# A change to a kernel

A Trainium2 kernel in raw Bass. Each change is traced through the code before it is run; then its result is given, and at the end why.

## The inputs

The reference program's inputs, by name, type and shape:

~~~text
dense_ctx: float32 [1024, 16]
ids: int32 [1024, 32]
tbl_0: float32 [12500, 16]
tbl_1: float32 [125000, 16]
tbl_2: float32 [12500, 16]
tbl_3: float32 [12500, 16]
tbl_4: float32 [1000, 16]
tbl_5: float32 [1250, 16]
tbl_6: float32 [1250, 16]
tbl_7: float32 [1250, 16]
tbl_8: float32 [125000, 16]
tbl_9: float32 [1250, 16]
tbl_10: float32 [1250, 16]
tbl_11: float32 [1250, 16]
tbl_12: float32 [1000, 16]
tbl_13: float32 [1000, 16]
tbl_14: float32 [12500, 16]
tbl_15: float32 [1000, 16]
tbl_16: float32 [1000, 16]
tbl_17: float32 [125000, 16]
tbl_18: float32 [1000, 16]
tbl_19: float32 [1000, 16]
tbl_20: float32 [12500, 16]
tbl_21: float32 [12500, 16]
tbl_22: float32 [1250, 16]
tbl_23: float32 [1250, 16]
tbl_24: float32 [1000, 16]
tbl_25: float32 [12500, 16]
tbl_26: float32 [125000, 16]
tbl_27: float32 [12500, 16]
tbl_28: float32 [12500, 16]
tbl_29: float32 [1000, 16]
tbl_30: float32 [1000, 16]
tbl_31: float32 [125000, 16]
W_top1: float32 [208, 512]
b_top1: float32 [512]
W_top2: float32 [512, 256]
b_top2: float32 [256]
W_top3: float32 [256, 1]
L0_rec_W0: float32 [32, 32, 64]
L0_rec_W1: float32 [32, 64, 64]
L0_rec_W2: float32 [32, 64, 64]
~~~

## The kernel

This version passes the check below.

~~~python
from contextlib import ExitStack
import concourse.bass as bass
from concourse import mybir
F32 = mybir.dt.float32
I32 = mybir.dt.int32
ALU = mybir.AluOpType
ACT = mybir.ActivationFunctionType
AX_X = mybir.AxisListType.X
P = 128
BATCH = 1024
FIELDS = 32
DIM = 16
HK = 64
LAYERS = 3
THREADS = 2
ROWS = 32
COLS = ROWS * DIM
UNITS = BATCH // (THREADS * ROWS)
TILES = BATCH // P
STEPS = FIELDS // 2
B_GATHER = P // FIELDS
GATHERS = ROWS // B_GATHER
Q = P // FIELDS
Q_APART = STEPS // 2
KEPT = 2 * FIELDS + Q_APART
BLOCK = 4
BLOCKS = STEPS // BLOCK
FIRST_STEP = {1: 0, 2: 2 * BLOCK}
DOUBLES = STEPS // 2
AHEAD = 2
SUM_TILES = 4
L0_STEPS = SUM_TILES + 1
DVE_RING = 10
WARM_UP = 16
UNIT_SLOTS = 2 * STEPS + L0_STEPS
DELTA = 16
L2_SLOT = STEPS + L0_STEPS
LEAD = 5
H1, H2 = 512, 256
REST = HK + DIM
MLP_CHUNKS = ((0, 512), (512, 384), (896, 128))
MLP_PARTS = [(layer, j) for layer, width in ((1, H1), (2, H2)) for j in range(width // P)] + [(3, 0)]
MLP_LOADS = 16 * 6
def begin(c, j):
    return DELTA * c + UNIT_SLOTS * j
def sum_slot(c, j):
    if j < 0:
        return begin(c, 0) - 6
    return begin(c, j) + (4 if j > 0 else (20, 10)[c])
def l0_slot(c, j):
    if j < 0:
        return begin(c, 0) - L0_STEPS
    return begin(c, j) + (26 if (c, j) == (0, 0) else STEPS)
def evac0_slot(c, j):
    if j < 0:
        return begin(c, 0) - 0.2
    return begin(c, j) + (32 if (c, j) == (0, 0) else 29)
def pool_doubles(c, j, layer):
    if j == 0 and layer == 1:
        return ()
    if j + AHEAD >= UNITS:
        return {1: (3, 6), 2: (3, 7)}[layer]
    return {1: (6,), 2: ((3, 7), (5,))[c]}[layer]
def by_pool(c, j, layer, i):
    return i // 2 in pool_doubles(c, j, layer)
def dve_positions(c, j, layer):
    return [i for i in range(STEPS) if not by_pool(c, j, layer, i)]
def dve_before(c, j, layer, i=0):
    whole = sum(len(dve_positions(c, n, l)) for n in range(j) for l in (1, 2))
    if layer == 2:
        whole += len(dve_positions(c, j, 1))
    return whole + sum(n < i for n in dve_positions(c, j, layer))
def pool_before(c, j, layer, i=0):
    whole = sum(len(pool_doubles(c, n, l)) for n in range(j) for l in (1, 2))
    if layer == 2:
        whole += len(pool_doubles(c, j, 1))
    return whole + sum(2 * d < i for d in pool_doubles(c, j, layer))
def dve_groups(c, j, layer):
    return [(i, 2) for i in range(0, STEPS, 2) if not by_pool(c, j, layer, i)]
def in_order(works):
    return [work[1:] for work in sorted(works, key=lambda work: work[0])]
def units():
    return [(c, j) for j in range(UNITS) for c in range(THREADS)]
def pe_order():
    works = []
    for c, j in [(c, -1) for c in range(THREADS)] + units():
        at = begin(c, j)
        if j >= 0:
            works += [(at + i, "step", c, j, 1, i) for i in range(STEPS)]
            works += [(at + L2_SLOT + i, "step", c, j, 2, i) for i in range(STEPS)]
        if j + 1 < UNITS:
            works.append((sum_slot(c, j) + 0.5, "sums", c, j + 1, 0, 0))
            works += [(l0_slot(c, j) + i, "layer0", c, j + 1, 0, i) for i in range(L0_STEPS)]
    for n, first in enumerate((begin(0, UNITS - 1) + STEPS, begin(1, UNITS - 1) + STEPS, begin(1, UNITS) + 1)):
        works += [(first + 1.5 * i + 0.7, "mlp", n, i, 0, 0) for i in range(len(MLP_PARTS))]
    return in_order(works)
def z_slot(layer, tile):
    j = 2 * tile + 1
    return {0: evac0_slot(1, j - 1) + 4, 1: begin(1, j) + STEPS + 5, 2: begin(1, j + 1) + 2}[layer]
def act_order():
    works = []
    for c, j in [(c, -1) for c in range(THREADS)] + units():
        at = begin(c, j)
        if j >= 0:
            works.append((at + STEPS, "finish", 1, c, j))
            works.append((at + UNIT_SLOTS, "finish", 2, c, j))
        if j + 1 < UNITS:
            works.append((sum_slot(c, j) + 1.5, "squares", 0, c, j + 1))
            works.append((evac0_slot(c, j), "finish", 0, c, j + 1))
    works += [(z_slot(layer, tile) + 1, "place", layer, tile, 0) for layer in range(LAYERS) for tile in range(TILES)]
    for n, first in enumerate((begin(0, UNITS - 1) + STEPS, begin(1, UNITS - 1) + STEPS, begin(1, UNITS) + 3.5)):
        works += [(first + 1.5 * i + 1.7, "mlp", n, i, 0) for i in range(len(MLP_PARTS))]
    return in_order(works)
def dve_order():
    works = []
    for c, j in units():
        at = begin(c, j)
        works += [(at + i - LEAD, "product", c, j, 1, i, width) for i, width in dve_groups(c, j, 1)]
        works += [(max(at + L2_SLOT + i - LEAD, at + STEPS + 2.5 + i / 100), "product", c, j, 2, i, width)
                  for i, width in dve_groups(c, j, 2)]
    works += [(z_slot(layer, tile), "sum", layer, tile, 0, 0, 0) for layer in range(LAYERS) for tile in range(TILES)]
    return in_order(works)
def pool_order():
    works = []
    for c, j in units():
        at = begin(c, j)
        works += [(at + 2 * d - 5, "product", c, j, 1, d) for d in pool_doubles(c, j, 1)]
        works += [(at + max(L2_SLOT + 2 * d - 5, 20), "product", c, j, 2, d) for d in pool_doubles(c, j, 2)]
        if j + AHEAD < UNITS:
            works += [(at - 3 + 3.7 * e, "gather", c, j + AHEAD, 0, e) for e in range(GATHERS)]
    return in_order(works)
def sp_order():
    works = []
    for c, j in units():
        at = begin(c, j)
        if j + 1 < UNITS:
            works.append((at + 22, "block", c, j + 1, 2))
            works.append((at + 26, "block", c, j + 1, 3))
        if j + 2 < UNITS:
            works.append((at + 28, "stage", c, j + 2, 0))
            works.append((at + 30, "block", c, j + 2, 0))
            works.append((at + 34, "block", c, j + 2, 1))
    works.append((begin(1, UNITS - 2) + UNIT_SLOTS, "mlp", 0, 0, 0))
    return in_order(works)
def cin_tower(nc, dense_ctx, ids, base, table, w_top1, b_top1, w_top2, b_top2, w_top3,
              w0_ab, w0_ba, w0_diag, in_pair, of_field, w1, w2, ident, out):
    with ExitStack() as ctx:
        def sb(name, shape, dt=F32):
            return ctx.enter_context(nc.sbuf_tensor(name, shape, dt))
        def psum(name, shape):
            return ctx.enter_context(nc.psum_tensor(name, shape, F32))
        def sem(name):
            return ctx.enter_context(nc.semaphore(name))
        def sems(name):
            return [sem(f"{name}{c}") for c in range(THREADS)]
        x0_rows = nc.dram_tensor("x0_rows", (THREADS * UNITS * KEPT, COLS), F32, kind="Internal").ap()
        x0_wide = sb("x0_wide", [P, THREADS, 6, BLOCK * COLS])
        dve_ring = sb("dve_ring", [P, THREADS, DVE_RING, COLS])
        pool_ring = sb("pool_ring", [P, THREADS, 2, COLS])
        gathered = sb("gathered", [P, THREADS, 2, GATHERS * DIM])
        pair_squares = sb("pair_squares", [P, THREADS, SUM_TILES, COLS])
        own_squares = sb("own_squares", [P, THREADS, COLS])
        x_sb = sb("x_sb", [P, 2, THREADS, COLS])
        layer_out = sb("layer_out", [P, LAYERS, 2, COLS])
        z_half = sb("z_half", [P, LAYERS, 2, ROWS])
        features = sb("features", [P, 2, BATCH])
        w0_sb = sb("w0_sb", [P, SUM_TILES, HK])
        w0d_sb = sb("w0d_sb", [P, HK])
        in_pair_sb = sb("in_pair_sb", [P, P])
        w_sb = [sb(f"w_sb{l}", [P, STEPS, HK]) for l in (1, 2)]
        ident_sb = sb("ident_sb", [P, P])
        idx = sb("idx", [P, THREADS * UNITS, GATHERS], I32)
        base_sb = sb("base_sb", [P, GATHERS], I32)
        acc = [psum(f"acc{i}", [P, COLS]) for i in range(2)]
        sums_ps = psum("sums_ps", [P, 2, COLS])
        x_ps = psum("x_ps", [P, 4, COLS])
        BANK = {(2, 0): 0, (1, 1): 1, (2, 1): 2, (1, 0): 3}
        w0b_sb = pool_ring[:, 0, 0, 0:SUM_TILES * HK].rearrange("p (t k) -> p t k", k=HK)
        of_field_sb = pool_ring[:, 0, 1, :].rearrange("p (t n) -> p t n", n=P)
        dense = pool_ring[:, 1, 0, 0:TILES * DIM].rearrange("p (t f) -> p t f", f=DIM)
        free0 = x0_wide[:, 0, 0:2, :].rearrange("p a n -> p (a n)")
        taken = [0]
        def mlp(n, rows=P):
            taken[0] += n
            return free0[0:rows, taken[0] - n:taken[0]]
        wt1 = mlp(2 * H1).rearrange("p (c j) -> p c j", c=2)
        wt2 = mlp(H1 // P * H2).rearrange("p (c j) -> p c j", j=H2)
        wt3 = mlp(H2 // P)
        b1 = mlp(H1 // P)
        b2 = mlp(H2 // P)
        y_sb = mlp(BATCH, 1)
        h1 = x0_wide[:, 1, 0:2, :].rearrange("p a (c n) -> p (a c) n", n=BATCH)
        h2 = pair_squares[:, 0].rearrange("p (c s) n -> p c (s n)", c=H2 // P)
        mlp_banks = [sums_ps[:, 0, :], sums_ps[:, 1, :], x_ps[:, BANK[1, 0], :]]
        weights = sem("weights")
        weights_b = sem("weights_b")
        w0_added = sem("w0_added")
        w0_halved = sem("w0_halved")
        w0_summed = sem("w0_summed")
        idx_loaded = sem("idx_loaded")
        idx_made = sem("idx_made")
        rows_gathered = [sems(f"rows_gathered{h}_") for h in range(2)]
        x0_staged = sems("x0_staged")
        near_loaded = sems("near_loaded")
        x0_loaded = [sems(f"x0_loaded{i}_") for i in range(6)]
        sums_made = sem("sums_made")
        squares_made = sem("squares_made")
        dve_made = sems("dve_made")
        dve_used = sems("dve_used")
        pool_made = sems("pool_made")
        pool_used = sems("pool_used")
        layer0_done = sems("layer0_done")
        x_ps_made = {l: sems(f"x_ps_made{l}_") for l in (1, 2)}
        x_sb_made = {l: sems(f"x_sb_made{l}_") for l in (1, 2)}
        out_made = [sems(f"out_made{l}_") for l in range(LAYERS)]
        z_half_made = [sem(f"z_half_made{l}") for l in range(LAYERS)]
        z_made = [sem(f"z_made{l}") for l in range(LAYERS)]
        dense_loaded = sem("dense_loaded")
        mlp_loaded = sem("mlp_loaded")
        dense_turned = sem("dense_turned")
        dense_made = sem("dense_made")
        mlp_done = sem("mlp_done")
        hidden_made = sem("hidden_made")
        y_written = sem("y_written")
        def block_slot(j, block):
            return 2 * (j % 2) + block if block < 2 else 2 + block
        def block_loads(j, block):
            return 16 * (j + 1 if block >= 2 else j // 2 + 1)
        def wait_block(eng, c, j, block):
            eng.wait_ge(x0_loaded[block_slot(j, block)][c], block_loads(j, block))
        def wait_first_step(eng, c, j):
            eng.wait_ge(near_loaded[c], 16 * (j + 1))
        def wait_layer(eng, layer, c, j):
            if layer == 0:
                eng.wait_ge(layer0_done[c], j + 1)
            elif by_pool(c, j, layer, STEPS - 1):
                eng.wait_ge(pool_used[c], pool_before(c, j, layer, STEPS))
            else:
                eng.wait_ge(dve_used[c], dve_before(c, j, layer, STEPS))
        def step_at(layer, i):
            return (FIRST_STEP[layer] + i) % STEPS
        def x0_step(c, j, layer, i, width=1):
            t = step_at(layer, i)
            return x0_wide[:, c, block_slot(j, t // BLOCK), (t % BLOCK) * COLS:(t % BLOCK + width) * COLS]
        def sum_number(c, j):
            return THREADS * j + c
        def sum_banks(c, j):
            if (c, j) == (1, 0):
                return BANK[1, 1]
            return BANK[2, 0] if c == 0 and j != 1 else BANK[2, 1]
        def out_half(c):
            return slice(c * HK, (c + 1) * HK)
        def mlp_number(n, i):
            return len(MLP_PARTS) * n + i
        block = ctx.enter_context(nc.Block())
        @block.sync
        def _(sp):
            def rows_of(c, j):
                return x0_rows[(THREADS * j + c) * KEPT:(THREADS * j + c + 1) * KEPT, :]
            def stage(c, j):
                sp.wait_ge(rows_gathered[j % 2][c], 16 * GATHERS * (j // 2 + 1))
                rows, wide = rows_of(c, j), GATHERS * DIM
                sp.dma_start(bass.AP(rows.tensor, rows.offset, [[wide, P], [FIELDS * COLS, 2], [1, wide]]),
                             gathered[:, c, j % 2, :].unsqueeze(1).broadcast_to([P, 2, wide])).then_inc(x0_staged[c], 16)
                again = Q_APART * B_GATHER
                sp.dma_start(bass.AP(rows.tensor, rows.offset + 2 * FIELDS * COLS, [[wide, again], [1, wide]]),
                             gathered[0:again, c, j % 2, :]).then_inc(x0_staged[c], 16)
            def load_steps(c, j, t, n, done):
                rows = rows_of(c, j)
                src = bass.AP(rows.tensor, rows.offset + t * COLS,
                              [[COLS, FIELDS], [Q_APART * COLS, Q], [1, n * COLS]])
                sp.dma_start(x0_step(c, j, 1, t, n), src).then_inc(done, 16)
            def load_block(c, j, blk):
                if blk == 0:
                    load_steps(c, j, 0, 1, near_loaded[c])
                    load_steps(c, j, 1, BLOCK - 1, x0_loaded[block_slot(j, 0)][c])
                else:
                    load_steps(c, j, blk * BLOCK, BLOCK, x0_loaded[block_slot(j, blk)][c])
            def block_read(c, j, blk):
                last = (BLOCK * blk - FIRST_STEP[2]) % STEPS + BLOCK
                sp.wait_ge(dve_made[c], dve_before(c, j, 2, last))
                if pool_before(c, j, 2, last):
                    sp.wait_ge(pool_made[c], pool_before(c, j, 2, last))
            sp.dma_start(idx[:], ids).then_inc(idx_loaded, 16)
            sp.dma_start(base_sb[:], base).then_inc(idx_loaded, 16)
            sp.dma_start(dense, dense_ctx.rearrange("(t p) f -> p t f", p=P)).then_inc(dense_loaded, 16)
            sp.dma_start(ident_sb[:], ident).then_inc(weights, 16)
            sp.dma_start(w0_sb[:], w0_ab).then_inc(weights_b, 16)
            sp.dma_start(w0b_sb, w0_ba).then_inc(weights_b, 16)
            sp.dma_start(of_field_sb, of_field).then_inc(weights, 16)
            sp.dma_start(w0d_sb[:], w0_diag).then_inc(weights, 16)
            sp.dma_start(in_pair_sb[:], in_pair).then_inc(weights, 16)
            sp.dma_start(w_sb[0][:], w1).then_inc(weights, 16)
            sp.dma_start(w_sb[1][:], w2).then_inc(weights, 16)
            for j in range(2):
                for c in range(THREADS):
                    stage(c, j)
                    sp.wait_ge(x0_staged[c], 32 * (j + 1))
                    for blk in range(BLOCKS if j == 0 else 2):
                        load_block(c, j, blk)
            for work, c, j, blk in in_order_of_sp:
                if work == "stage":
                    stage(c, j)
                elif work == "block":
                    if blk < 2:
                        block_read(c, j - 2, blk)
                        if blk == 0:
                            sp.wait_ge(x0_staged[c], 32 * (j + 1))
                    else:
                        block_read(c, j - 1, blk)
                    load_block(c, j, blk)
                else:
                    for thread in range(THREADS):
                        block_read(thread, UNITS - 2, 1)
                    sp.dma_start(wt1[:, 0, :], w_top1[0:P, :]).then_inc(mlp_loaded, 16)
                    sp.dma_start(wt1[0:REST, 1, :], w_top1[P:, :]).then_inc(mlp_loaded, 16)
                    sp.dma_start(wt2, w_top2.rearrange("(c p) j -> p c j", p=P)).then_inc(mlp_loaded, 16)
                    sp.dma_start(wt3, w_top3).then_inc(mlp_loaded, 16)
                    sp.dma_start(b1, b_top1).then_inc(mlp_loaded, 16)
                    sp.dma_start(b2, b_top2).then_inc(mlp_loaded, 16)
            for n, (first, rows) in enumerate(MLP_CHUNKS):
                sp.wait_ge(hidden_made, mlp_number(n + 1, 0))
                sp.dma_start(out[first:first + rows, :].rearrange("n a -> a n"),
                             y_sb[:, first:first + rows]).then_inc(y_written, 16)
            sp.wait_ge(y_written, 16 * len(MLP_CHUNKS))
        @block.gpsimd
        def _(pool):
            def gather(c, j, e):
                if e == 0 and j >= 2:
                    pool.wait_ge(x0_staged[c], 32 * (j - 1))
                unit = THREADS * j + c
                pool.indirect_dma_start(
                    gathered[:, c, j % 2, e * DIM:(e + 1) * DIM], None, table,
                    bass.IndirectOffsetOnAxis(ap=idx[:, unit, e:e + 1], axis=0)).then_inc(rows_gathered[j % 2][c], 16)
            def product(c, j, layer, d):
                if d == pool_doubles(c, j, layer)[0]:
                    pool.wait_ge(x_sb_made[layer][c], 2 * (j + 1))
                if layer == 1:
                    wait_block(pool, c, j, 2 * d // BLOCK)
                n = pool_before(c, j, layer, 2 * d)
                if n:
                    pool.wait_ge(pool_used[c], n)
                nc.gpsimd.tensor_tensor(
                    pool_ring[:, c], x0_step(c, j, layer, 2 * d, 2).rearrange("p (s n) -> p s n", n=COLS),
                    x_sb[:, layer - 1, c, :].unsqueeze(1).broadcast_to([P, 2, COLS]),
                    ALU.mult).then_inc(pool_made[c], 1)
            pool.wait_ge(idx_loaded, 32)
            nc.gpsimd.tensor_tensor(idx[:, 0, :], idx[:, 0, :], base_sb[:], ALU.add).then_inc(idx_made, 1)
            pool.wait_ge(idx_made, 1)
            for e in range(GATHERS):
                gather(0, 0, e)
            rest = base_sb[:].unsqueeze(1).broadcast_to([P, THREADS * UNITS - 1, GATHERS])
            nc.gpsimd.tensor_tensor(idx[:, 1:, :], idx[:, 1:, :], rest, ALU.add).then_inc(idx_made, 1)
            pool.wait_ge(idx_made, 2)
            for c, j in ((1, 0), (0, 1), (1, 1)):
                for e in range(GATHERS):
                    gather(c, j, e)
            pool.wait_ge(w0_summed, 1)
            for work, c, j, layer, i in in_order_of_pool:
                if work == "gather":
                    gather(c, j, i)
                else:
                    product(c, j, layer, i)
        @block.scalar
        def _(act):
            def squares(c, j):
                n = sum_number(c, j)
                act.wait_ge(sums_made, 4 * (n + 1))
                bank = sum_banks(c, j)
                nc.scalar.activation(pair_squares[:, c, 0:2, :], x_ps[:, bank:bank + 2, :],
                                     ACT.Square).then_inc(squares_made, 1)
                nc.scalar.activation(pair_squares[:, c, 2:4, :], sums_ps[:], ACT.Square).then_inc(squares_made, 1)
                wait_first_step(act, c, j)
                nc.scalar.activation(own_squares[:, c, :], x0_step(c, j, 1, 0), ACT.Square,
                                     scale=Q ** -0.5).then_inc(squares_made, 1)
            def finish(layer, c, j):
                a, h, tile = acc[j % 2], j % 2, j // 2
                wait_layer(act, layer, c, j)
                if layer == 0 and c == 0 and j > 0:
                    act.wait_ge(squares_made, 3 * sum_number(1, j) + 1)
                if layer == 0 and c == 1 and 0 < j < UNITS - 1:
                    act.wait_ge(squares_made, 3 * sum_number(0, j + 1) + 1)
                if layer == 1 and j < UNITS - 1 and (c, j) != (0, 0):
                    act.wait_ge(squares_made, 3 * sum_number(c, j + 1) + 1)
                if layer < 2:
                    for half in range(2):
                        nc.scalar.activation(x_ps[out_half(half), BANK[layer + 1, c], :], a[out_half(c), :],
                                             ACT.Relu).then_inc(x_ps_made[layer + 1][c], 1)
                if tile > 0:
                    act.wait_ge(z_half_made[layer], tile)
                nc.scalar.activation(layer_out[out_half(c), layer, h, :], a[out_half(c), :],
                                     ACT.Relu).then_inc(out_made[layer][c], 1)
                if layer < 2:
                    act.wait_ge(out_made[layer][c], j + 1)
                    for half in range(2):
                        nc.scalar.copy(x_sb[out_half(half), layer, c, :],
                                       layer_out[out_half(c), layer, h, :]).then_inc(x_sb_made[layer + 1][c], 1)
            def place(layer, tile):
                act.wait_ge(z_half_made[layer], tile + 1)
                rows = slice(HK, P) if layer == 1 else slice(0, HK)
                to = features[rows, layer // 2, tile * P:(tile + 1) * P].rearrange("k (h c r) -> k h c r", h=2, c=2)
                for c in range(THREADS):
                    nc.scalar.copy(to[:, :, c, :], z_half[out_half(c), layer, :, :]).then_inc(z_made[layer], 1)
            def hidden(n, i):
                (layer, j), (first, rows) = MLP_PARTS[i], MLP_CHUNKS[n]
                act.wait_ge(mlp_done, mlp_number(n, i) + 1)
                bank = mlp_banks[mlp_number(n, i) % len(mlp_banks)]
                if layer == 3:
                    nc.scalar.copy(y_sb[:, first:first + rows], bank[0:1, 0:rows]).then_inc(hidden_made, 1)
                else:
                    bias, dst = ((b1, h1), (b2, h2))[layer - 1]
                    nc.scalar.activation(dst[:, j, first:first + rows], bank[:, 0:rows], ACT.Relu,
                                         bias=bias[:, j:j + 1]).then_inc(hidden_made, 1)
            act.wait_ge(w0_added, 1)
            nc.scalar.mul(w0_sb[:], w0_sb[:], 0.5).then_inc(w0_halved, 1)
            act.wait_ge(dense_turned, 1)
            for h in range(2):
                nc.scalar.copy(features[HK:REST, 1, h * COLS:(h + 1) * COLS], sums_ps[0:DIM, h, :]).then_inc(dense_made, 1)
            for work, *at in in_order_of_act:
                if work == "squares":
                    squares(*at[1:])
                elif work == "finish":
                    finish(*at)
                elif work == "place":
                    place(*at[:2])
                else:
                    hidden(*at[:2])
        @block.vector
        def _(dve):
            def product(c, j, layer, i, width):
                if i == dve_groups(c, j, layer)[0][0]:
                    dve.wait_ge(x_ps_made[layer][c], 2 * (j + 1))
                if layer == 1 and (i % BLOCK == 0 or by_pool(c, j, layer, i - 1)):
                    wait_block(dve, c, j, i // BLOCK)
                    if i == 0:
                        wait_first_step(dve, c, j)
                n = dve_before(c, j, layer, i)
                if n + width > DVE_RING:
                    dve.wait_ge(dve_used[c], n + width - DVE_RING)
                slot = n % DVE_RING
                nc.vector.tensor_tensor(
                    dve_ring[:, c, slot:slot + width, :],
                    x0_step(c, j, layer, i, width).rearrange("p (s n) -> p s n", n=COLS),
                    x_ps[:, BANK[layer, c], :].unsqueeze(1).broadcast_to([P, width, COLS]),
                    ALU.mult).then_inc(dve_made[c], width)
            def sum_over_d(layer, tile):
                for c in range(THREADS):
                    dve.wait_ge(out_made[layer][c], 2 * tile + 2)
                if tile > 0:
                    dve.wait_ge(z_made[layer], 2 * tile)
                nc.vector.tensor_reduce(z_half[:, layer].rearrange("p h r -> p (h r)"),
                                        layer_out[:, layer].rearrange("p h (r d) -> p (h r) d", d=DIM),
                                        AX_X, ALU.add).then_inc(z_half_made[layer], 1)
            dve.wait_ge(weights_b, 32)
            nc.vector.tensor_tensor(w0_sb[:], w0_sb[:], w0b_sb, ALU.add).then_inc(w0_added, 1)
            dve.wait_ge(dense_made, 2)
            dve.wait_ge(w0_summed, 1)
            nc.vector.tensor_tensor(w0d_sb[:], w0d_sb[:], sums_ps[:, 0, 0:HK], ALU.subtract).then_inc(w0_added, 1)
            for work, c, j, layer, i, width in in_order_of_dve:
                if work == "product":
                    product(c, j, layer, i, width)
                else:
                    sum_over_d(c, j)
        @block.tensor
        def _(pe):
            def sums(c, j):
                n = sum_number(c, j)
                wait_first_step(pe, c, j)
                if n:
                    pe.wait_ge(squares_made, 3 * n)
                if c == 0 and j > 1:
                    pe.wait_ge(dve_made[0], dve_before(0, j - 1, 1))
                    pe.wait_ge(dve_made[1], dve_before(1, j - 2, 2))
                if c == 1 and j > 0 or (c, j) == (0, 1):
                    pe.wait_ge(dve_made[0], dve_before(0, j - 1, 2))
                    if j > 1:
                        pe.wait_ge(dve_made[1], dve_before(1, j - 1, 1))
                bank = sum_banks(c, j)
                for q in range(SUM_TILES):
                    to = x_ps[:, bank + q, :] if q < 2 else sums_ps[:, q - 2, :]
                    rows = slice(q * FIELDS, (q + 1) * FIELDS)
                    nc.tensor.matmul(to, in_pair_sb[rows, :], x0_step(c, j, 1, 0)[rows, :],
                                     start=True, stop=True).then_inc(sums_made, 1)
            def layer0(c, j, i):
                a = acc[j % 2][out_half(c), :]
                if i == 0:
                    if j > 1:
                        pe.wait_ge(out_made[2][c], j - 1)
                    pe.wait_ge(squares_made, 3 * sum_number(c, j) + 1)
                if i >= 2:
                    pe.wait_ge(squares_made, 3 * sum_number(c, j) + (2 if i < SUM_TILES else 3))
                if i < SUM_TILES:
                    nc.tensor.matmul(a, w0_sb[:, i, :], pair_squares[:, c, i, :], start=(i == 0), stop=False)
                else:
                    nc.tensor.matmul(a, w0d_sb[:], own_squares[:, c, :],
                                     start=False, stop=True).then_inc(layer0_done[c], 1)
            def step(c, j, layer, i):
                a = acc[j % 2][out_half(c), :]
                if i == 0:
                    pe.wait_ge(out_made[layer - 1][c], j + 1)
                w = w_sb[layer - 1][:, step_at(layer, i), :]
                first, last = i == 0, i == STEPS - 1
                if by_pool(c, j, layer, i):
                    if i % 2 == 0:
                        pe.wait_ge(pool_made[c], pool_before(c, j, layer, i) + 1)
                    done = nc.tensor.matmul(a, w, pool_ring[:, c, i % 2, :], start=first, stop=last)
                    if i % 2:
                        done.then_inc(pool_used[c], 1)
                else:
                    at, width = [group for group in dve_groups(c, j, layer) if group[0] <= i][-1]
                    n = dve_before(c, j, layer, at)
                    if i == at:
                        pe.wait_ge(dve_made[c], n + width)
                    done = nc.tensor.matmul(a, w, dve_ring[:, c, n % DVE_RING + i - at, :], start=first, stop=last)
                    if i == at + width - 1:
                        done.then_inc(dve_used[c], width)
            def mlp_product(n, i):
                (layer, j), (first, rows) = MLP_PARTS[i], MLP_CHUNKS[n]
                number, cols = mlp_number(n, i), slice(first, first + rows)
                bank, out_cols = mlp_banks[number % len(mlp_banks)][:, 0:rows], slice(j * P, (j + 1) * P)
                if number == 0:
                    pe.wait_ge(mlp_loaded, MLP_LOADS)
                    pe.wait_ge(squares_made, 3 * THREADS * UNITS)
                    pe.wait_ge(dve_made[0], dve_before(0, UNITS - 1, 2))
                if i == 0:
                    for l in range(LAYERS):
                        pe.wait_ge(z_made[l], 2 * (first + rows) // P)
                if number >= len(mlp_banks):
                    pe.wait_ge(hidden_made, number - len(mlp_banks) + 1)
                if layer == 1:
                    nc.tensor.matmul(bank, wt1[:, 0, out_cols], features[:, 0, cols], start=True, stop=False)
                    last = nc.tensor.matmul(bank, wt1[0:REST, 1, out_cols], features[0:REST, 1, cols],
                                            start=False, stop=True)
                elif layer == 2:
                    for k in range(H1 // P):
                        if j == 0:
                            pe.wait_ge(hidden_made, mlp_number(n, MLP_PARTS.index((1, k))) + 1)
                        last = nc.tensor.matmul(bank, wt2[:, k, out_cols], h1[:, k, cols],
                                                start=(k == 0), stop=(k == H1 // P - 1))
                else:
                    for k in range(H2 // P):
                        pe.wait_ge(hidden_made, mlp_number(n, MLP_PARTS.index((2, k))) + 1)
                        last = nc.tensor.matmul(bank[0:1, :], wt3[:, k:k + 1], h2[:, k, cols],
                                                start=(k == 0), stop=(k == H2 // P - 1))
                last.then_inc(mlp_done, 1)
            pe.wait_ge(dense_loaded, 16)
            pe.wait_ge(weights, 16 * 6)
            for t in range(TILES):
                last = nc.tensor.matmul(sums_ps[0:DIM, t // 4, t % 4 * P:(t % 4 + 1) * P],
                                        dense[:, t, :], ident_sb[:], start=True, stop=True)
            last.then_inc(dense_turned, 1)
            pe.wait_ge(w0_halved, 1)
            pe.wait_ge(dense_made, 2)
            for t in range(SUM_TILES):
                last = nc.tensor.matmul(sums_ps[:, 0, 0:HK], of_field_sb[:, t, :], w0_sb[:, t, :],
                                        start=(t == 0), stop=(t == SUM_TILES - 1))
            last.then_inc(w0_summed, 1)
            pe.wait_ge(rows_gathered[0][0], 16 * GATHERS)
            for _ in range(WARM_UP):
                nc.tensor.matmul(acc[1][:, 0:P], ident_sb[:], ident_sb[:], start=True, stop=True)
            pe.wait_ge(w0_added, 2)
            for work, *at in in_order_of_pe:
                if work == "sums":
                    sums(*at[:2])
                elif work == "layer0":
                    layer0(at[0], at[1], at[3])
                elif work == "step":
                    step(*at)
                else:
                    mlp_product(*at[:2])
in_order_of_pe, in_order_of_act, in_order_of_dve = pe_order(), act_order(), dve_order()
in_order_of_pool, in_order_of_sp = pool_order(), sp_order()
def kernel(**inputs):
    import numpy as np
    import concourse.bacc as bacc
    from concourse.bass_utils import run_bass_kernel_spmd
    w0 = np.asarray(inputs["L0_rec_W0"])
    p, step = np.meshgrid(np.arange(P), np.arange(STEPS), indexing="ij")
    field_at = (p // Q + step + Q_APART * (p % Q)) % FIELDS
    field = field_at[:, 0]
    a, b = np.triu_indices(FIELDS, 1)
    slot = np.arange(len(a))
    arrays = {"w0_diag": w0[field, field], "ident": np.eye(P, dtype=np.float32)}
    for name, values in (("w0_ab", w0[a, b]), ("w0_ba", w0[b, a])):
        tiles = np.zeros((P, SUM_TILES, HK), np.float32)
        tiles[slot % P, slot // P] = values
        arrays[name] = tiles
    arrays["of_field"] = np.zeros((P, SUM_TILES, P), np.float32)
    arrays["of_field"][slot % P, slot // P] = (a[:, None] == field) | (b[:, None] == field)
    arrays["in_pair"] = np.concatenate([arrays["of_field"][:, q, q * FIELDS:(q + 1) * FIELDS].T for q in range(Q)])
    for name in ("b_top1", "b_top2", "W_top3"):
        arrays[name] = np.asarray(inputs[name]).reshape(-1, P).T
    for name in ["dense_ctx", "W_top1", "W_top2"]:
        arrays[name] = np.asarray(inputs[name])
    tables = [np.asarray(inputs[f"tbl_{f}"]) for f in range(FIELDS)]
    arrays["table"] = np.concatenate(tables)
    starts = np.concatenate([[0], np.cumsum([len(rows) for rows in tables])[:-1]]).astype(np.int32)
    arrays["base"] = np.repeat(np.repeat(starts, B_GATHER)[:, None], GATHERS, axis=1)
    ids = np.asarray(inputs["ids"]).reshape(THREADS * UNITS, B_GATHER, GATHERS, FIELDS)
    arrays["ids"] = ids.transpose(3, 1, 0, 2).reshape(P, THREADS * UNITS, GATHERS)
    for layer in (1, 2):
        arrays[f"w{layer}"] = np.asarray(inputs[f"L0_rec_W{layer}"])[field_at, p % HK]
    nc = bacc.Bacc("TRN2", target_bir_lowering=False, num_devices=1)
    ap, feed = {}, {}
    for name, value in arrays.items():
        feed[f"in_{name}"] = np.ascontiguousarray(value)
        ap[name] = nc.dram_tensor(f"in_{name}", value.shape, mybir.dt.from_np(value.dtype), kind="ExternalInput").ap()
    out = nc.dram_tensor("out_y", (BATCH, 1), F32, kind="ExternalOutput").ap()
    cin_tower(nc, ap["dense_ctx"], ap["ids"], ap["base"], ap["table"], ap["W_top1"], ap["b_top1"],
              ap["W_top2"], ap["b_top2"], ap["W_top3"], ap["w0_ab"], ap["w0_ba"], ap["w0_diag"], ap["in_pair"], ap["of_field"],
              ap["w1"], ap["w2"], ap["ident"], out)
    result = run_bass_kernel_spmd(nc, [feed], core_ids=[0])
    return result.results[0]["out_y"]
~~~

## The check

Each version is built for the chip and then run in the instruction-level simulator with its race detector on. The run must end, and the outputs must be finite and agree with the reference within bounds. A version can fail by a data race, a semaphore race, a deadlock, NaN or inf, wrong values, a read of memory that it has not written, or a refusal by the build. The simulator fills memory that was never written with NaN and refuses most reads of bytes that still belong to an earlier tile.

## Change 1, to the kernel above

~~~diff
--- before.py
+++ after.py
@@ -39,7 +39,8 @@
 H1, H2 = 512, 256
 REST = HK + DIM
 MLP_CHUNKS = ((0, 512), (512, 384), (896, 128))
-MLP_PARTS = [(layer, j) for layer, width in ((1, H1), (2, H2)) for j in range(width // P)] + [(3, 0)]
+MLP_PARTS = [(layer, j) for layer, width in ((1, H1), (2, H2)) for j in range(width // HK)] + [(3, 0)]
+MLP_STEPS = {1: 2, 2: H1 // P, 3: H2 // P}
 MLP_LOADS = 16 * 6
 def begin(c, j):
     return DELTA * c + UNIT_SLOTS * j
@@ -77,6 +78,29 @@
     return whole + sum(2 * d < i for d in pool_doubles(c, j, layer))
 def dve_groups(c, j, layer):
     return [(i, 2) for i in range(0, STEPS, 2) if not by_pool(c, j, layer, i)]
+def mlp_plan():
+    first = [begin(c, UNITS - 1) + STEPS for c in range(THREADS)]
+    last = [begin(c, UNITS) for c in range(THREADS)]
+    layer1, layer2 = range(H1 // HK), range(H1 // HK, (H1 + H2) // HK)
+    end = len(MLP_PARTS) - 1
+    runs = [(0, first[0], [(0, i) for i in layer1[0:2]]),
+            (1, first[1], [(0, i) for i in layer1[2:4]]),
+            (0, last[0], [(0, i) for i in layer1[4:8]] + [(0, i) for i in layer2[0:2]]),
+            (0, last[1], [(0, layer2[2])] + [(1, i) for i in layer1[0::2]] + [(2, i) for i in layer1[0::2]]
+             + [(1, i) for i in layer2[0::2]] + [(0, end)] + [(2, i) for i in layer2[0::2]] + [(1, end), (2, end)]),
+            (1, last[1], [(0, layer2[3])] + [(1, i) for i in layer1[1::2]] + [(2, i) for i in layer1[1::2]]
+             + [(1, i) for i in layer2[1::2]] + [(2, i) for i in layer2[1::2]])]
+    plan = []
+    for half, at, parts in runs:
+        for n, i in parts:
+            steps = MLP_STEPS[MLP_PARTS[i][0]]
+            one = MLP_CHUNKS[n][1] / COLS
+            plan.append((at, one, half, n, i))
+            at += steps * one
+    return sorted(plan)
+def mlp_done_order():
+    ends = [(at + one * (MLP_STEPS[MLP_PARTS[i][0]] - 1), at, n, i, half) for at, one, half, n, i in mlp_plan()]
+    return [(end + 1.2, n, i, half) for end, at, n, i, half in sorted(ends)]
 def in_order(works):
     return [work[1:] for work in sorted(works, key=lambda work: work[0])]
 def units():
@@ -91,8 +115,8 @@
         if j + 1 < UNITS:
             works.append((sum_slot(c, j) + 0.5, "sums", c, j + 1, 0, 0))
             works += [(l0_slot(c, j) + i, "layer0", c, j + 1, 0, i) for i in range(L0_STEPS)]
-    for n, first in enumerate((begin(0, UNITS - 1) + STEPS, begin(1, UNITS - 1) + STEPS, begin(1, UNITS) + 1)):
-        works += [(first + 1.5 * i + 0.7, "mlp", n, i, 0, 0) for i in range(len(MLP_PARTS))]
+    for number, (at, one, half, n, i) in enumerate(mlp_plan()):
+        works += [(at + one * k, "mlp", number, half, n, i, k) for k in range(MLP_STEPS[MLP_PARTS[i][0]])]
     return in_order(works)
 def z_slot(layer, tile):
     j = 2 * tile + 1
@@ -108,8 +132,7 @@
             works.append((sum_slot(c, j) + 1.5, "squares", 0, c, j + 1))
             works.append((evac0_slot(c, j), "finish", 0, c, j + 1))
     works += [(z_slot(layer, tile) + 1, "place", layer, tile, 0) for layer in range(LAYERS) for tile in range(TILES)]
-    for n, first in enumerate((begin(0, UNITS - 1) + STEPS, begin(1, UNITS - 1) + STEPS, begin(1, UNITS) + 3.5)):
-        works += [(first + 1.5 * i + 1.7, "mlp", n, i, 0) for i in range(len(MLP_PARTS))]
+    works += [(at, "mlp", half, n, i) for at, n, i, half in mlp_done_order()]
     return in_order(works)
 def dve_order():
     works = []
@@ -140,7 +163,7 @@
             works.append((at + 28, "stage", c, j + 2, 0))
             works.append((at + 30, "block", c, j + 2, 0))
             works.append((at + 34, "block", c, j + 2, 1))
-    works.append((begin(1, UNITS - 2) + UNIT_SLOTS, "mlp", 0, 0, 0))
+    works.append((begin(0, UNITS - 1) + 1, "mlp", 0, 0, 0))
     return in_order(works)
 def cin_tower(nc, dense_ctx, ids, base, table, w_top1, b_top1, w_top2, b_top2, w_top3,
               w0_ab, w0_ba, w0_diag, in_pair, of_field, w1, w2, ident, out):
@@ -186,12 +209,18 @@
         wt1 = mlp(2 * H1).rearrange("p (c j) -> p c j", c=2)
         wt2 = mlp(H1 // P * H2).rearrange("p (c j) -> p c j", j=H2)
         wt3 = mlp(H2 // P)
-        b1 = mlp(H1 // P)
-        b2 = mlp(H2 // P)
+        b1 = mlp(H1 // HK)
+        b2 = mlp(H2 // HK)
         y_sb = mlp(BATCH, 1)
         h1 = x0_wide[:, 1, 0:2, :].rearrange("p a (c n) -> p (a c) n", n=BATCH)
         h2 = pair_squares[:, 0].rearrange("p (c s) n -> p c (s n)", c=H2 // P)
-        mlp_banks = [sums_ps[:, 0, :], sums_ps[:, 1, :], x_ps[:, BANK[1, 0], :]]
+        mlp_banks = [sums_ps[:, 0, :], sums_ps[:, 1, :], x_ps[:, BANK[1, 0], :], x_ps[:, BANK[2, 0], :]]
+        mlp_starts = [(n, i) for _, _, _, n, i in mlp_plan()]
+        mlp_ends = [(n, i) for _, n, i, _ in mlp_done_order()]
+        def mlp_bank(n, i):
+            return mlp_banks[mlp_starts.index((n, i)) % len(mlp_banks)]
+        def mlp_count(n, i):
+            return mlp_ends.index((n, i)) + 1
         weights = sem("weights")
         weights_b = sem("weights_b")
         w0_added = sem("w0_added")
@@ -250,8 +279,6 @@
             return BANK[2, 0] if c == 0 and j != 1 else BANK[2, 1]
         def out_half(c):
             return slice(c * HK, (c + 1) * HK)
-        def mlp_number(n, i):
-            return len(MLP_PARTS) * n + i
         block = ctx.enter_context(nc.Block())
         @block.sync
         def _(sp):
@@ -310,8 +337,7 @@
                         block_read(c, j - 1, blk)
                     load_block(c, j, blk)
                 else:
-                    for thread in range(THREADS):
-                        block_read(thread, UNITS - 2, 1)
+                    block_read(0, UNITS - 2, 1)
                     sp.dma_start(wt1[:, 0, :], w_top1[0:P, :]).then_inc(mlp_loaded, 16)
                     sp.dma_start(wt1[0:REST, 1, :], w_top1[P:, :]).then_inc(mlp_loaded, 16)
                     sp.dma_start(wt2, w_top2.rearrange("(c p) j -> p c j", p=P)).then_inc(mlp_loaded, 16)
@@ -319,7 +345,7 @@
                     sp.dma_start(b1, b_top1).then_inc(mlp_loaded, 16)
                     sp.dma_start(b2, b_top2).then_inc(mlp_loaded, 16)
             for n, (first, rows) in enumerate(MLP_CHUNKS):
-                sp.wait_ge(hidden_made, mlp_number(n + 1, 0))
+                sp.wait_ge(hidden_made, mlp_count(n, len(MLP_PARTS) - 1))
                 sp.dma_start(out[first:first + rows, :].rearrange("n a -> a n"),
                              y_sb[:, first:first + rows]).then_inc(y_written, 16)
             sp.wait_ge(y_written, 16 * len(MLP_CHUNKS))
@@ -401,16 +427,16 @@
                 to = features[rows, layer // 2, tile * P:(tile + 1) * P].rearrange("k (h c r) -> k h c r", h=2, c=2)
                 for c in range(THREADS):
                     nc.scalar.copy(to[:, :, c, :], z_half[out_half(c), layer, :, :]).then_inc(z_made[layer], 1)
-            def hidden(n, i):
+            def hidden(half, n, i):
                 (layer, j), (first, rows) = MLP_PARTS[i], MLP_CHUNKS[n]
-                act.wait_ge(mlp_done, mlp_number(n, i) + 1)
-                bank = mlp_banks[mlp_number(n, i) % len(mlp_banks)]
+                act.wait_ge(mlp_done, mlp_count(n, i))
+                bank = mlp_bank(n, i)
                 if layer == 3:
                     nc.scalar.copy(y_sb[:, first:first + rows], bank[0:1, 0:rows]).then_inc(hidden_made, 1)
                 else:
                     bias, dst = ((b1, h1), (b2, h2))[layer - 1]
-                    nc.scalar.activation(dst[:, j, first:first + rows], bank[:, 0:rows], ACT.Relu,
-                                         bias=bias[:, j:j + 1]).then_inc(hidden_made, 1)
+                    nc.scalar.activation(dst[out_half(j % 2), j // 2, first:first + rows], bank[out_half(half), 0:rows],
+                                         ACT.Relu, bias=bias[out_half(half), j:j + 1]).then_inc(hidden_made, 1)
             act.wait_ge(w0_added, 1)
             nc.scalar.mul(w0_sb[:], w0_sb[:], 0.5).then_inc(w0_halved, 1)
             act.wait_ge(dense_turned, 1)
@@ -424,7 +450,7 @@
                 elif work == "place":
                     place(*at[:2])
                 else:
-                    hidden(*at[:2])
+                    hidden(*at)
         @block.vector
         def _(dve):
             def product(c, j, layer, i, width):
@@ -514,35 +540,37 @@
                     done = nc.tensor.matmul(a, w, dve_ring[:, c, n % DVE_RING + i - at, :], start=first, stop=last)
                     if i == at + width - 1:
                         done.then_inc(dve_used[c], width)
-            def mlp_product(n, i):
+            def mlp_step(number, half, n, i, k):
                 (layer, j), (first, rows) = MLP_PARTS[i], MLP_CHUNKS[n]
-                number, cols = mlp_number(n, i), slice(first, first + rows)
-                bank, out_cols = mlp_banks[number % len(mlp_banks)][:, 0:rows], slice(j * P, (j + 1) * P)
-                if number == 0:
+                cols, w_cols = slice(first, first + rows), slice(j * HK, (j + 1) * HK)
+                bank = mlp_bank(n, i)[out_half(half), 0:rows]
+                if number == 0 and k == 0:
                     pe.wait_ge(mlp_loaded, MLP_LOADS)
                     pe.wait_ge(squares_made, 3 * THREADS * UNITS)
+                    pe.wait_ge(dve_made[1], dve_before(1, UNITS - 2, 2, STEPS))
+                    pe.wait_ge(pool_made[1], pool_before(1, UNITS - 2, 2, STEPS))
                     pe.wait_ge(dve_made[0], dve_before(0, UNITS - 1, 2))
-                if i == 0:
-                    for l in range(LAYERS):
-                        pe.wait_ge(z_made[l], 2 * (first + rows) // P)
-                if number >= len(mlp_banks):
-                    pe.wait_ge(hidden_made, number - len(mlp_banks) + 1)
+                if number == len(mlp_banks) - 1 and k == 0:
+                    pe.wait_ge(dve_made[0], dve_before(0, UNITS - 1, 2, STEPS))
+                if number >= len(mlp_banks) and k == 0:
+                    pe.wait_ge(hidden_made, mlp_count(*mlp_starts[number - len(mlp_banks)]))
                 if layer == 1:
-                    nc.tensor.matmul(bank, wt1[:, 0, out_cols], features[:, 0, cols], start=True, stop=False)
-                    last = nc.tensor.matmul(bank, wt1[0:REST, 1, out_cols], features[0:REST, 1, cols],
-                                            start=False, stop=True)
+                    if k == 0:
+                        for l in range(LAYERS):
+                            pe.wait_ge(z_made[l], 2 * (first + rows) // P)
+                    rows_in = slice(0, REST if k else P)
+                    w, x = wt1[rows_in, k, w_cols], features[rows_in, k, cols]
                 elif layer == 2:
-                    for k in range(H1 // P):
-                        if j == 0:
-                            pe.wait_ge(hidden_made, mlp_number(n, MLP_PARTS.index((1, k))) + 1)
-                        last = nc.tensor.matmul(bank, wt2[:, k, out_cols], h1[:, k, cols],
-                                                start=(k == 0), stop=(k == H1 // P - 1))
-                else:
-                    for k in range(H2 // P):
-                        pe.wait_ge(hidden_made, mlp_number(n, MLP_PARTS.index((2, k))) + 1)
-                        last = nc.tensor.matmul(bank[0:1, :], wt3[:, k:k + 1], h2[:, k, cols],
-                                                start=(k == 0), stop=(k == H2 // P - 1))
-                last.then_inc(mlp_done, 1)
+                    for before in (2 * k, 2 * k + 1):
+                        pe.wait_ge(hidden_made, mlp_count(n, MLP_PARTS.index((1, before))))
+                    w, x = wt2[:, k, w_cols], h1[:, k, cols]
+                else:
+                    for before in (2 * k, 2 * k + 1):
+                        pe.wait_ge(hidden_made, mlp_count(n, MLP_PARTS.index((2, before))))
+                    w, x, bank = wt3[:, k:k + 1], h2[:, k, cols], bank[0:1, :]
+                done = nc.tensor.matmul(bank, w, x, start=(k == 0), stop=(k == MLP_STEPS[layer] - 1))
+                if k == MLP_STEPS[layer] - 1:
+                    done.then_inc(mlp_done, 1)
             pe.wait_ge(dense_loaded, 16)
             pe.wait_ge(weights, 16 * 6)
             for t in range(TILES):
@@ -567,7 +595,7 @@
                 elif work == "step":
                     step(*at)
                 else:
-                    mlp_product(*at[:2])
+                    mlp_step(*at)
 in_order_of_pe, in_order_of_act, in_order_of_dve = pe_order(), act_order(), dve_order()
 in_order_of_pool, in_order_of_sp = pool_order(), sp_order()
 def kernel(**inputs):
@@ -588,8 +616,9 @@
     arrays["of_field"] = np.zeros((P, SUM_TILES, P), np.float32)
     arrays["of_field"][slot % P, slot // P] = (a[:, None] == field) | (b[:, None] == field)
     arrays["in_pair"] = np.concatenate([arrays["of_field"][:, q, q * FIELDS:(q + 1) * FIELDS].T for q in range(Q)])
-    for name in ("b_top1", "b_top2", "W_top3"):
-        arrays[name] = np.asarray(inputs[name]).reshape(-1, P).T
+    for name in ("b_top1", "b_top2"):
+        arrays[name] = np.tile(np.asarray(inputs[name]).reshape(-1, HK).T, (2, 1))
+    arrays["W_top3"] = np.asarray(inputs["W_top3"]).reshape(-1, P).T
     for name in ["dense_ctx", "W_top1", "W_top2"]:
         arrays[name] = np.asarray(inputs[name])
     tables = [np.asarray(inputs[f"tbl_{f}"]) for f in range(FIELDS)]
~~~

### Trace

1. The hunks in order.
 - `MLP_PARTS` is cut in 64-column parts: 8 for layer 1, 4 for layer 2, and index 12 as the end. `MLP_STEPS` is {1: 2, 2: 4, 3: 2}.
 - `mlp_plan` and `mlp_done_order` are new and set the PE and ACT MLP order.
 - The SP "mlp" work moves to slot `begin(0, 15) + 1` = 556.
 - `b1` and `b2` become 8 and 4 columns wide. A fourth MLP bank is added, `x_ps[:, BANK[2, 0], :]`. Helpers `mlp_bank` and `mlp_count` are new.
 - SP loses `block_read(1, 14, 1)`. The output waits use `mlp_count`.
 - `hidden` works on one half of a bank. `mlp_step` replaces `mlp_product`, with new waits.
 - The host tiles the biases to 128 rows.

2. The plan by hand. `begin` gives 555 and 571 for unit 15, then 592 and 608 for the ends. Starts, numbered:
 - 0 (0,0)@571, 1 (0,1)@573, 2 (0,2)@587, 3 (0,3)@589, 4–7 (0,4..7)@592, 594, 596, 598, 8 (0,8)@600, 9 (0,9)@604.
 - 10 and 11 (0,10), (0,11)@608. 12–19 (1,0..7)@612 to 616.5. 20–27 (2,0..7)@618 to 619.5. 28 and 29 (1,8), (1,9)@620. 30 and 31 (1,10), (1,11)@623.
 - 32 (2,9)@626, 33 (0,12)@626, 34 (2,11)@627, 35 (2,8)@628, 36 (2,10)@629, 37 (1,12)@630, 38 (2,12)@631.5.

 That is 39 = 3·13, each part once. All end parts have half 0, which suits `bank[0:1, 0:rows]` in `hidden`.

3. Does `mlp_done` count in the order that `mlp_ends` assumes? PE sorts by slot, with ties in number order (at, one, half, n, i). The done order sorts by (end, at, n, i, half). Ties in both end and start occur only for pairs such as (1,0)/(1,1), where half and i agree. At 626 the ends differ, 626.75 and 627. All slots are multiples of 0.25, exact in floats. The orders agree, and ACT's sort keeps them with +1.2.

4. Bank reuse: `number % 4`, with a wait for `mlp_count` of number−4. Number 4@592 needs (0,0), whose last matmul is at 572. Number 14@613.5 needs (0,10), ended 611. Number 24@619 needs (2,0), ended 618.25. Number 35@628 needs (1,11), ended 625.25. Number 38 needs (2,11), ended 627.75. Each awaited part, with every part ahead of it in done order, is issued earlier on PE. Concurrent parts such as 10 and 11 sit in banks 2 and 3, so one group's `start` cannot clear another's bits; the Trainium skill (PSUM) gives the cleared region as a bank × written quadrants.

5. First use of each bank. Banks 0 and 1 (`sums_ps`): `squares_made` ≥ 96 covers the last ACT read. Bank 2 (`x_ps` 3) last held x of (0,15) layer 1, read by DVE: `dve_before(0, 15, 2)` at number 0 covers it. Bank 3 (`x_ps` 0) holds x for (0,15) layer 2. Is it free at number 3? `if number == len(mlp_banks) - 1` waits `dve_before(0, 15, 2, STEPS)`, all DVE products. Pool reads `x_sb`, not PSUM. Closed.

6. Can the number 3 wait deadlock? PE is at slot 589 while steps 14 and 15 of (0,15) layer 2 come at 590 and 591. `pool_doubles(0, 15, 2)` is (3, 7), so steps 14 and 15 are Pool's. The last DVE group is i=12. Its ring wait leaves 8 earlier products needing to be consumed, and those PE steps precede 589. DVE's earlier queue holds (1,15) layer 1 products up to slot 580, whose ring frees come from PE steps before 587. No cycle.

7. Weight loads at SP 556. `free0` is thread 0, slots 0 and 1: 4096 elements against 1024+1024+2+8+4+1024 = 3086. The last blocks there are (0,14) blocks 0 and 1, as j=15 uses slots 2 and 3. `block_read(0, 14, 1)` gives last = (4−8)%16+4 = 16, so it waits for every DVE and Pool product of the unit. PE sums and ACT own squares of (0,14) precede those through layer 0 and `x_ps_made`. The block (1,15,2) work also at 556 sorts first; (1,15,3)@560 follows, behind a wait on products queued by 548. No hang.

8. The removed thread-1 wait guarded `h1`, `x0_wide[:, 1, 0:2, :]`, last read by (1,14). Who protects it now? At number 0, PE waits `dve_made[1]` ≥ `dve_before(1, 14, 2, STEPS)` and the same of `pool_made[1]`. ACT writes `h1` only after `mlp_done`, which follows that PE wait. Those products depend on PE steps up to slot 570, all before 571; Pool's last one is queued at 564 and needs only the PE step of slot 562. Thus both ordering and progress hold. `h2` overlays `pair_squares[:, 0]`, whose last reader, layer 0 of (0,15), is far earlier on PE.

9. Layer inputs. Layer 2 step k waits for `(1, 2k)` and `(1, 2k+1)`, exactly the two 64-row halves of `h1[:, k]`. ACT writes `dst[out_half(j % 2), j // 2]`, feature 64j+p, matching `wt2` chunk k. (0,8) k=3@603 needs (0,7), ended 599. (1,8)@620 needs (1,7), ended 617.25. Layer 3: (2,12) k=0@631.5 needs (2,8) and (2,9), k=1@631.75 needs (2,10), ended 629.75. All earlier.

10. z waits: chunk 0 needs 8 (tiles 0–3), chunk 1 needs 14, chunk 2 needs 16. Place of layer 2 tile 7 is at ACT 611, before chunk 2 starts@618. On ACT, `finish` (1,0,15)@571 precedes hidden (0,0)@573.2; `finish` (1,1,15)@587 precedes (0,2)@589.2; `finish` (2,1,15)@608 needs PE 607. Each ACT wait on PE points to an earlier PE slot.

11. Operands. `wt1[0:80, 1, w_cols]` pairs with `features[0:80, 1, cols]`, both loaded or written. Outputs of layers 1 and 2 have 64 rows from partition 0 or 64, like `acc`. The bias is read at `out_half(half)`, the input's half, and the host duplicates it, so a differing output half gets the same values. Host shapes (128, 8) and (128, 4) equal `b1` and `b2`. Tuples match: `("mlp", number, half, n, i, k)` into `mlp_step(*at)`, and `(half, n, i)` into `hidden`.

12. The output DMAs wait 12-part counts (0,12), (1,12), (2,12), rising in done order, each after its `y_sb` copy.

13. Nothing open remains. The riskiest new access is ACT's early write of `h1` over thread 1's x0 blocks, closed by `pe.wait_ge(dve_made[1], dve_before(1, UNITS - 2, 2, STEPS))` with its Pool twin. The forecast is a pass.

Verdict before the run: it passes the check (chance of passing: 90 in 100).

### Result

The version passed the check. It also gave the right result on a Trainium2 chip.

## Why change 1 passed

A near version failed with a data race:

~~~text
PsumBankConflict: PSUM bank conflict (core 0): PE WRITE(sums_ps) and the earlier Activation READ(sums_ps) both use PSUM bank 3, partitions 0-31, and nothing orders them: the earlier instruction is Activation instruction #523 and engine PE is only synchronized with Activation instructions through #521.
Prior Instruction I-2601 : ACT TensorCopy wait:S[mlp_done]>=22 out=[dt.float32@x0_wide_set+2062:[[24576, 1], [1, 512]]] in=[dt.float32@sums_ps_set+512:[[1024, 1], [1, 512]]]  update:S[hidden_made]++1
[cut]
~~~

From that version to this one (the hunks that bear on the fault; 4 others are left out):

~~~diff
--- before.py
+++ after.py
@@ -87,6 +87,6 @@
             (1, first[1], [(0, i) for i in layer1[2:4]]),
             (0, last[0], [(0, i) for i in layer1[4:8]] + [(0, i) for i in layer2[0:2]]),
-            (0, last[1], [(0, layer2[2])] + [(1, i) for i in layer1[0::2]] + [(0, end)] + [(2, i) for i in layer1[0::2]]
-             + [(1, i) for i in layer2[0::2]] + [(2, i) for i in layer2[0::2]] + [(1, end), (2, end)]),
+            (0, last[1], [(0, layer2[2])] + [(1, i) for i in layer1[0::2]] + [(2, i) for i in layer1[0::2]]
+             + [(1, i) for i in layer2[0::2]] + [(0, end)] + [(2, i) for i in layer2[0::2]] + [(1, end), (2, end)]),
             (1, last[1], [(0, layer2[3])] + [(1, i) for i in layer1[1::2]] + [(2, i) for i in layer1[1::2]]
              + [(1, i) for i in layer2[1::2]] + [(2, i) for i in layer2[1::2]])]
@@ -95,7 +95,11 @@
         for n, i in parts:
             steps = MLP_STEPS[MLP_PARTS[i][0]]
-            plan.append((at, at + steps * MLP_CHUNKS[n][1] / COLS, half, n, i))
-            at = plan[-1][1]
+            one = MLP_CHUNKS[n][1] / COLS
+            plan.append((at, one, half, n, i))
+            at += steps * one
     return sorted(plan)
+def mlp_done_order():
+    ends = [(at + one * (MLP_STEPS[MLP_PARTS[i][0]] - 1), at, n, i, half) for at, one, half, n, i in mlp_plan()]
+    return [(end + 1.2, n, i, half) for end, at, n, i, half in sorted(ends)]
 def in_order(works):
     return [work[1:] for work in sorted(works, key=lambda work: work[0])]
@@ -130,5 +133,5 @@
             works.append((evac0_slot(c, j), "finish", 0, c, j + 1))
     works += [(z_slot(layer, tile) + 1, "place", layer, tile, 0) for layer in range(LAYERS) for tile in range(TILES)]
-    works += [(end, "mlp", number, half, n, i) for number, (at, end, half, n, i) in enumerate(mlp_plan())]
+    works += [(at, "mlp", half, n, i) for at, n, i, half in mlp_done_order()]
     return in_order(works)
 def dve_order():
@@ -213,5 +216,10 @@
         h2 = pair_squares[:, 0].rearrange("p (c s) n -> p c (s n)", c=H2 // P)
         mlp_banks = [sums_ps[:, 0, :], sums_ps[:, 1, :], x_ps[:, BANK[1, 0], :], x_ps[:, BANK[2, 0], :]]
-        number_of = {(n, i): number for number, (_, _, _, n, i) in enumerate(mlp_plan())}
+        mlp_starts = [(n, i) for _, _, _, n, i in mlp_plan()]
+        mlp_ends = [(n, i) for _, n, i, _ in mlp_done_order()]
+        def mlp_bank(n, i):
+            return mlp_banks[mlp_starts.index((n, i)) % len(mlp_banks)]
+        def mlp_count(n, i):
+            return mlp_ends.index((n, i)) + 1
         weights = sem("weights")
         weights_b = sem("weights_b")
@@ -420,8 +428,8 @@
                 for c in range(THREADS):
                     nc.scalar.copy(to[:, :, c, :], z_half[out_half(c), layer, :, :]).then_inc(z_made[layer], 1)
-            def hidden(number, half, n, i):
+            def hidden(half, n, i):
                 (layer, j), (first, rows) = MLP_PARTS[i], MLP_CHUNKS[n]
-                act.wait_ge(mlp_done, number + 1)
-                bank = mlp_banks[number % len(mlp_banks)]
+                act.wait_ge(mlp_done, mlp_count(n, i))
+                bank = mlp_bank(n, i)
                 if layer == 3:
                     nc.scalar.copy(y_sb[:, first:first + rows], bank[0:1, 0:rows]).then_inc(hidden_made, 1)
@@ -546,5 +554,5 @@
                     pe.wait_ge(dve_made[0], dve_before(0, UNITS - 1, 2, STEPS))
                 if number >= len(mlp_banks) and k == 0:
-                    pe.wait_ge(hidden_made, number - len(mlp_banks) + 1)
+                    pe.wait_ge(hidden_made, mlp_count(*mlp_starts[number - len(mlp_banks)]))
                 if layer == 1:
                     if k == 0:
~~~

The place most easily broken is the reuse of a PSUM bank by the MLP. In the near version parts start in one order and end in another, because a chunk 0 matmul takes 1 slot and a chunk 2 matmul 0.25. `hidden_made` is a bare count, so the count awaited must be the evacuation rank of the part that last held the bank. `pe.wait_ge(hidden_made, mlp_count(*mlp_starts[number - len(mlp_banks)]))` gives that rank, `hidden` waits `mlp_count(n, i)`, and ACT works in `mlp_done_order()`.

The near version waited `number - len(mlp_banks) + 1`, a rank in start order, while ACT sorted by `end`. There (0,12) was number 21, from 618 to 620; ACT took (2,1), (2,3) and (2,5) first, so its copy made count 24. Number 25, the next user of `sums_ps[:, 1, :]`, waited for only 22, met by (2,3). The message fits: the copy waits `mlp_done` >= 22, is Activation #523, and PE is synchronized only through #521. The PE instruction is not named, so number 25 is likely.

The count rule comes from the code. The Trainium skill (PSUM) makes two engines on one bank and quadrant a collision. The thread 1 reads before `h1` are closed by the new `dve_made[1]` and `pool_made[1]` waits.

The trace in hindsight. The forecast was right. Steps 3 and 4 decided it: PE and ACT share one end order, and each reused bank waits for its former part by `mlp_count`. The recount gives the same 39 parts, starts and banks.

Step 8 is false in "Those products depend on PE steps up to slot 570". The last DVE group, i=12, needs in its layer only steps 0 and 1, done at 556, and Pool's last double needs 562, so the latest is 562. The finding stands.

Step 6 misstates the ring wait with "leaves 8 earlier products needing to be consumed". For i=12 the wait asks, in its layer, only for steps 0 and 1, at 576 and 577, and lets the 8 later products stay in the ring. No cycle arises either way.

Step 4 sampled the reuses and left out (0,12): number 37 at 630 needs number 33, ended at 627, which also holds. The simulator pass and the chip run settle the doubts about progress at number 3 and about the early weight loads. No step rested on left-out lines.

To carry over. When matmul groups of different lengths are interleaved over rotating PSUM banks and one counting semaphore reports their evacuation, check that each bank wait uses the evacuation rank of the part that held the bank, not its start number.
